# DLRM tower: dense layers of one tile pipelined into the next tile, pick gaps regrouped, and the table-split and one-hot prologue reordered with separate buffers

A Trainium2 kernel in raw Bass, reviewed for correctness before it was run.

## The reference

~~~python
import numpy as np
import jax
import jax.numpy as jnp
def _softmax(x, axis=-1):
    return jax.nn.softmax(x, axis=axis)
def _gelu(x):
    return jax.nn.gelu(x, approximate=True)
def _silu(x):
    return jax.nn.silu(x)
def _sigmoid(x):
    return jax.nn.sigmoid(x)
def _layernorm(x, axis=-1, eps=1e-05):
    m = jnp.mean(x, axis=axis, keepdims=True)
    v = jnp.var(x, axis=axis, keepdims=True)
    return (x - m) / jnp.sqrt(v + eps)
def _scatter_add(tgt, idx, src, axis=0):
    return tgt.at[idx].add(src)
def _segment_sum(src, seg, n):
    return jax.ops.segment_sum(src, seg, n)
kernel_name = 'mk_dlrm_tower_d1_rec_r8_10e807'
def setup_inputs(seed: int=0):
    np.random.seed(seed)
    _w = jnp.asarray
    def _rec_inputs():
        import jax
        import jax.numpy as jnp
        _tk = jax.random.key(seed)
        ids = jnp.stack([jax.random.randint(jax.random.fold_in(_tk, 200 + f), (2048,), 0, v, jnp.int32) for f, v in enumerate([1000, 1250, 1250, 125000, 12500, 12500, 1250, 1000, 12500, 1250, 1250, 1250, 1250, 1250, 12500, 1000, 1000, 1250, 1250, 1250, 12500, 1000, 1250, 1250, 12500, 1000])], axis=1)
        tbl_0 = 0.05 * jax.random.normal(jax.random.fold_in(_tk, 500 + 0), (1000, 128), jnp.float32)
        tbl_1 = 0.05 * jax.random.normal(jax.random.fold_in(_tk, 500 + 1), (1250, 128), jnp.float32)
        tbl_2 = 0.05 * jax.random.normal(jax.random.fold_in(_tk, 500 + 2), (1250, 128), jnp.float32)
        tbl_3 = 0.05 * jax.random.normal(jax.random.fold_in(_tk, 500 + 3), (125000, 128), jnp.float32)
        tbl_4 = 0.05 * jax.random.normal(jax.random.fold_in(_tk, 500 + 4), (12500, 128), jnp.float32)
        tbl_5 = 0.05 * jax.random.normal(jax.random.fold_in(_tk, 500 + 5), (12500, 128), jnp.float32)
        tbl_6 = 0.05 * jax.random.normal(jax.random.fold_in(_tk, 500 + 6), (1250, 128), jnp.float32)
        tbl_7 = 0.05 * jax.random.normal(jax.random.fold_in(_tk, 500 + 7), (1000, 128), jnp.float32)
        tbl_8 = 0.05 * jax.random.normal(jax.random.fold_in(_tk, 500 + 8), (12500, 128), jnp.float32)
        tbl_9 = 0.05 * jax.random.normal(jax.random.fold_in(_tk, 500 + 9), (1250, 128), jnp.float32)
        tbl_10 = 0.05 * jax.random.normal(jax.random.fold_in(_tk, 500 + 10), (1250, 128), jnp.float32)
        tbl_11 = 0.05 * jax.random.normal(jax.random.fold_in(_tk, 500 + 11), (1250, 128), jnp.float32)
        tbl_12 = 0.05 * jax.random.normal(jax.random.fold_in(_tk, 500 + 12), (1250, 128), jnp.float32)
        tbl_13 = 0.05 * jax.random.normal(jax.random.fold_in(_tk, 500 + 13), (1250, 128), jnp.float32)
        tbl_14 = 0.05 * jax.random.normal(jax.random.fold_in(_tk, 500 + 14), (12500, 128), jnp.float32)
        tbl_15 = 0.05 * jax.random.normal(jax.random.fold_in(_tk, 500 + 15), (1000, 128), jnp.float32)
        tbl_16 = 0.05 * jax.random.normal(jax.random.fold_in(_tk, 500 + 16), (1000, 128), jnp.float32)
        tbl_17 = 0.05 * jax.random.normal(jax.random.fold_in(_tk, 500 + 17), (1250, 128), jnp.float32)
        tbl_18 = 0.05 * jax.random.normal(jax.random.fold_in(_tk, 500 + 18), (1250, 128), jnp.float32)
        tbl_19 = 0.05 * jax.random.normal(jax.random.fold_in(_tk, 500 + 19), (1250, 128), jnp.float32)
        tbl_20 = 0.05 * jax.random.normal(jax.random.fold_in(_tk, 500 + 20), (12500, 128), jnp.float32)
        tbl_21 = 0.05 * jax.random.normal(jax.random.fold_in(_tk, 500 + 21), (1000, 128), jnp.float32)
        tbl_22 = 0.05 * jax.random.normal(jax.random.fold_in(_tk, 500 + 22), (1250, 128), jnp.float32)
        tbl_23 = 0.05 * jax.random.normal(jax.random.fold_in(_tk, 500 + 23), (1250, 128), jnp.float32)
        tbl_24 = 0.05 * jax.random.normal(jax.random.fold_in(_tk, 500 + 24), (12500, 128), jnp.float32)
        tbl_25 = 0.05 * jax.random.normal(jax.random.fold_in(_tk, 500 + 25), (1000, 128), jnp.float32)
        _rk = jax.random.fold_in(_tk, 7)
        r_dense_features = -0.000520686 + 1.00062 * jax.random.normal(jax.random.fold_in(_rk, 101), (2048, 128), jnp.float32)
        W_top1 = 0.0405887 * jax.random.normal(jax.random.fold_in(_tk, 801), (607, 512), jnp.float32)
        W_top2 = 0.0441942 * jax.random.normal(jax.random.fold_in(_tk, 802), (512, 256), jnp.float32)
        W_top3 = 0.0625 * jax.random.normal(jax.random.fold_in(_tk, 803), (256, 1), jnp.float32)
        b_top1 = jnp.zeros((512,), jnp.float32)
        b_top2 = jnp.zeros((256,), jnp.float32)
        return (r_dense_features, ids, tbl_0, tbl_1, tbl_2, tbl_3, tbl_4, tbl_5, tbl_6, tbl_7, tbl_8, tbl_9, tbl_10, tbl_11, tbl_12, tbl_13, tbl_14, tbl_15, tbl_16, tbl_17, tbl_18, tbl_19, tbl_20, tbl_21, tbl_22, tbl_23, tbl_24, tbl_25, W_top1, b_top1, W_top2, b_top2, W_top3)
    r_dense_features, ids, tbl_0, tbl_1, tbl_2, tbl_3, tbl_4, tbl_5, tbl_6, tbl_7, tbl_8, tbl_9, tbl_10, tbl_11, tbl_12, tbl_13, tbl_14, tbl_15, tbl_16, tbl_17, tbl_18, tbl_19, tbl_20, tbl_21, tbl_22, tbl_23, tbl_24, tbl_25, W_top1, b_top1, W_top2, b_top2, W_top3 = _rec_inputs()
    def _L0_rec_setup():
        import jax, jax.numpy as jnp
        import numpy as np
        B, F, D = (2048, 26, 128)
        key = jax.random.key(seed)
        k1, k2 = jax.random.split(key)
        dense_features = jax.random.normal(k1, (B, D), dtype=jnp.float32)
        sparse_values = jax.random.normal(k2, (B, F, D), dtype=jnp.float32)
        return {'dense_features': dense_features, 'sparse_values': sparse_values}
    _L0_rec_all = _L0_rec_setup()
    _L0_rec_in = {k: v for k, v in _L0_rec_all.items() if k in ()}
    del _L0_rec_all
    return {'r_dense_features': r_dense_features, 'ids': ids, 'tbl_0': tbl_0, 'tbl_1': tbl_1, 'tbl_2': tbl_2, 'tbl_3': tbl_3, 'tbl_4': tbl_4, 'tbl_5': tbl_5, 'tbl_6': tbl_6, 'tbl_7': tbl_7, 'tbl_8': tbl_8, 'tbl_9': tbl_9, 'tbl_10': tbl_10, 'tbl_11': tbl_11, 'tbl_12': tbl_12, 'tbl_13': tbl_13, 'tbl_14': tbl_14, 'tbl_15': tbl_15, 'tbl_16': tbl_16, 'tbl_17': tbl_17, 'tbl_18': tbl_18, 'tbl_19': tbl_19, 'tbl_20': tbl_20, 'tbl_21': tbl_21, 'tbl_22': tbl_22, 'tbl_23': tbl_23, 'tbl_24': tbl_24, 'tbl_25': tbl_25, 'W_top1': W_top1, 'b_top1': b_top1, 'W_top2': W_top2, 'b_top2': b_top2, 'W_top3': W_top3}
def reference(r_dense_features, ids, tbl_0, tbl_1, tbl_2, tbl_3, tbl_4, tbl_5, tbl_6, tbl_7, tbl_8, tbl_9, tbl_10, tbl_11, tbl_12, tbl_13, tbl_14, tbl_15, tbl_16, tbl_17, tbl_18, tbl_19, tbl_20, tbl_21, tbl_22, tbl_23, tbl_24, tbl_25, W_top1, b_top1, W_top2, b_top2, W_top3):
    import jax
    import jax.numpy as jnp
    def _L0_rec_ref(dense_features, sparse_values):
        import jax, jax.numpy as jnp
        import numpy as np
        B, F, D = (2048, 26, 128)
        sd = jnp.einsum('bfd,bd->bf', sparse_values, dense_features)
        ss = jnp.einsum('bfd,bgd->bfg', sparse_values, sparse_values)
        iu, ju = jnp.triu_indices(F, k=1)
        pairs = ss[:, iu, ju]
        return jnp.concatenate([dense_features, sd, pairs], axis=1)
    e = jnp.stack([tbl_0[ids[:, 0]], tbl_1[ids[:, 1]], tbl_2[ids[:, 2]], tbl_3[ids[:, 3]], tbl_4[ids[:, 4]], tbl_5[ids[:, 5]], tbl_6[ids[:, 6]], tbl_7[ids[:, 7]], tbl_8[ids[:, 8]], tbl_9[ids[:, 9]], tbl_10[ids[:, 10]], tbl_11[ids[:, 11]], tbl_12[ids[:, 12]], tbl_13[ids[:, 13]], tbl_14[ids[:, 14]], tbl_15[ids[:, 15]], tbl_16[ids[:, 16]], tbl_17[ids[:, 17]], tbl_18[ids[:, 18]], tbl_19[ids[:, 19]], tbl_20[ids[:, 20]], tbl_21[ids[:, 21]], tbl_22[ids[:, 22]], tbl_23[ids[:, 23]], tbl_24[ids[:, 24]], tbl_25[ids[:, 25]]], axis=1)
    z = _L0_rec_ref(r_dense_features, e)
    z = z.reshape(z.shape[0], -1)
    h = jnp.concatenate([z, r_dense_features], axis=1)
    h = jnp.maximum(h @ W_top1 + b_top1, 0.0)
    h = jnp.maximum(h @ W_top2 + b_top2, 0.0)
    y = h @ W_top3
    return y
_drawn_inputs = setup_inputs
def setup_inputs(seed=0):
    import zlib
    import numpy as np
    out = dict(_drawn_inputs(seed))
    spreads = {'b_top1': (0.0, 0.1), 'b_top2': (0.0, 0.1)}
    factors = {}
    for name, (base, spread) in spreads.items():
        noise = np.random.default_rng([zlib.crc32(name.encode()), seed]).standard_normal(out[name].shape)
        drawn = base * np.exp(spread * noise) if base else spread * noise
        out[name] = jnp.asarray(drawn.astype(out[name].dtype))
    for name, factor in factors.items():
        out[name] = (out[name] * factor).astype(out[name].dtype)
    return out
~~~

## The kernel before

This version passed the check below.

~~~python
import concourse.bass as bass
from concourse import mybir
from contextlib import ExitStack
F32 = mybir.dt.float32
BF16 = mybir.dt.bfloat16
F16 = mybir.dt.float16
I32 = mybir.dt.int32
ACT = mybir.ActivationFunctionType
ALU = mybir.AluOpType
P = 128
TABLES = 26
VECS = TABLES + 1
SLOTS = 32
SHIFTS = (VECS - 1) // 2
PAIRS = VECS * SHIFTS
VECS_PER_CHUNK = 9
CHUNKS = VECS // VECS_PER_CHUNK
CHUNK = VECS_PER_CHUNK * SHIFTS
QUADS = P // 4
PER_FILL = 4
FILLS = QUADS // PER_FILL
PICKED = [0, 7, 15, 16]
ROWS = 1000
PARTS = 8
ROWS_PER_PART = ROWS // PARTS
SPLIT = 3
GATHERED = [f for f in range(TABLES) if f not in PICKED]
DENSE = len(GATHERED)
ORDER = [*GATHERED, TABLES, *PICKED]
GROUP = 4
GROUPS = [list(range(g, min(g + GROUP, DENSE + 1))) for g in range(0, DENSE + 1, GROUP)]
NG = len(GROUPS)
NP = len(PICKED)
EARLY = 2
TURN_GAPS = (NG + 1) // 2
GAPS = TURN_GAPS + 4
GRAM_GAP, PAIRS_GAP, L1_GAP, L2_GAP = range(TURN_GAPS, GAPS)
PICKS = NP * PARTS * SPLIT
PICK_SHARES = [5] * (TURN_GAPS - 1) + [6, 18, 4, 4]
PICK_SHARES.append(PICKS // 2 - sum(PICK_SHARES))
PICK_AT = [sum((PICK_SHARES * 2)[:k]) for k in range(2 * GAPS + 1)]
def picks_complete(s, *gaps):
    per_table = PARTS * SPLIT
    return [k for g in gaps for k in range(NP)
            if PICK_AT[s * GAPS + g] < (k + 1) * per_table <= PICK_AT[s * GAPS + g + 1]]
SPLIT_ORDER = [(k, a) for k0 in range(0, NP, 2) for a in range(SPLIT) for k in range(k0, min(k0 + 2, NP))]
TAKEN_ORDER = [(k, a) for k, a in SPLIT_ORDER if a < SPLIT - 1]
def pair_rows():
    rows = []
    for v in range(VECS):
        for k in range(1, SHIFTS + 1):
            a, b = sorted((ORDER[v], ORDER[(v + k) % VECS]))
            if b == TABLES:
                rows.append(P + a)
            else:
                rows.append(P + TABLES + a * TABLES - a * (a + 1) // 2 + b - a - 1)
    return rows
def dlrm_tower(nc, dense, ids, picked_ids, tables, w1_pairs, w1_dense, b1, w2, b2, w3, eye, row_of, out):
    B = dense.shape[0]
    TILES = B // P
    ROUNDS = TILES // 2
    WIDE = 2 * P
    H1, H2 = w2.shape
    M1, M2 = H1 // P, H2 // P
    dense_v = dense.rearrange("(p t) d -> p t d", t=TILES)
    ids_v = ids.rearrange("(p t) f -> p t f", t=TILES)
    out_v = out.rearrange("b o -> o b")
    ctx = ExitStack()
    with ctx:
        def sb(name, shape, dt=F32):
            return ctx.enter_context(nc.sbuf_tensor(name, shape, dt))
        def pb(name, shape):
            return ctx.enter_context(nc.psum_tensor(name, shape, F32))
        def sem(name):
            return ctx.enter_context(nc.semaphore(name))
        ident = sb("ident", [P, P])
        rowid = sb("rowid", [ROWS_PER_PART, PARTS])
        w1p = sb("w1p", [CHUNK, CHUNKS, H1])
        w1d2 = sb("w1d2", [P, 2, H1])
        w1d = sb("w1d", [P, H1])
        w2s = sb("w2s", [P, M1, H2])
        w3s = sb("w3s", [P, M2])
        b1s = sb("b1s", [P, M1])
        b2s = sb("b2s", [P, M2])
        idx = [sb(f"idx{s}", [P, TABLES], I32) for s in range(2)]
        rows = [sb(f"rows{s}", [P, DENSE + 1, P]) for s in range(2)]
        vecs = [sb(f"vecs{s}", [P, P, SLOTS]) for s in range(2)]
        blocks = sb("blocks", [P, QUADS, VECS])
        dots = sb("dots", [P, VECS + SHIFTS, SLOTS])
        packed = sb("packed", [P, PAIRS])
        pairs = sb("pairs", [CHUNK, CHUNKS, P])
        h1 = sb("h1", [P, M1, P])
        h2 = sb("h2", [P, M2, P])
        y = sb("y", [1, P, TILES])
        idb = sb("idb", [ROWS_PER_PART, NP, WIDE], I32)
        idh = sb("idh", [ROWS_PER_PART, NP, WIDE], F16)
        onehot = [sb(f"onehot{k}", [ROWS_PER_PART, PARTS, WIDE], BF16) for k in range(NP)]
        parts = [sb(f"parts{k}", [ROWS_PER_PART, PARTS, SPLIT, P], BF16) for k in range(NP)]
        picks = sb("picks", [P, NP, WIDE])
        left = [onehot[k][:, :, :].bitcast(F32) for k in range(NP)]
        shifted = dots[:, :, :].rearrange("p a b -> p (a b)")
        shifted = bass.AP(tensor=shifted.tensor, offset=shifted.offset + SLOTS,
                          ap=[list(shifted.ap[0]), [SLOTS + 1, VECS], [SLOTS, SHIFTS]])
        turned = [pb(f"turned{b}", [P, GROUP, P]) for b in range(2)]
        gram = [pb(f"gram{b}", [P, 512]) for b in range(2)]
        picked = [pb(f"picked{b}", [P, 512]) for b in range(2)]
        small = pb("small", [P, 512])
        pre1 = pb("pre1", [P, M1, P])
        pairs_ps = small[0:CHUNK, 0:CHUNKS * P].rearrange("p (c s) -> p c s", c=CHUNKS)
        pre2 = small[:, 0:M2 * P].rearrange("p (m s) -> p m s", m=M2)
        y_ps = small[0:1, CHUNKS * P:(CHUNKS + 1) * P]
        eye_landed = sem("eye_landed")
        rowid_landed = sem("rowid_landed")
        weights_landed = sem("weights_landed")
        table_landed = [sem(f"table_landed{k}") for k in range(NP)]
        part_split = sem("part_split")
        part_taken = sem("part_taken")
        early_ids_landed = sem("early_ids_landed")
        late_ids_landed = sem("late_ids_landed")
        ids_cast = sem("ids_cast")
        onehot_ready = [sem(f"onehot_ready{k}") for k in range(NP)]
        picked_full = [sem(f"picked_full{b}") for b in range(2)]
        picked_kept = [sem(f"picked_kept{b}") for b in range(2)]
        placed = sem("placed")
        idx_landed = [sem(f"idx_landed{s}") for s in range(2)]
        dense_landed = [sem(f"dense_landed{s}") for s in range(2)]
        rows_landed = [[sem(f"rows_landed{s}_{g}") for g in range(NG)] for s in range(2)]
        rows_used = [sem(f"rows_used{s}") for s in range(2)]
        gathers_begun = sem("gathers_begun")
        w1d_summed = sem("w1d_summed")
        pads_zeroed = sem("pads_zeroed")
        turned_full = [sem(f"turned_full{b}") for b in range(2)]
        turned_kept = [sem(f"turned_kept{b}") for b in range(2)]
        gram_full = [sem(f"gram_full{b}") for b in range(2)]
        gram_kept = [sem(f"gram_kept{b}") for b in range(2)]
        dots_ready = sem("dots_ready")
        packed_ready = sem("packed_ready")
        pairs_full = sem("pairs_full")
        pairs_kept = sem("pairs_kept")
        pre1_full = sem("pre1_full")
        h1_ready = sem("h1_ready")
        pre2_full = sem("pre2_full")
        h2_ready = sem("h2_ready")
        y_full = sem("y_full")
        y_kept = sem("y_kept")
        stored = sem("stored")
        WEIGHT_DMAS = 6
        PICK_USES = [(NP + 1) // 2, NP // 2]
        LATE = NP - EARLY
        def load_picked_ids(eng, first, last, r, landed):
            src = picked_ids[first:last, r, :]
            src = bass.AP(tensor=src.tensor, offset=src.offset, ap=[[0, ROWS_PER_PART]] + [list(a) for a in src.ap])
            eng.dma_start(idb[:, first:last, :], src).then_inc(landed, 16)
        block = ctx.enter_context(nc.Block())
        @block.sync
        def _(sp):
            def load_tile(i, s):
                sp.wait_ge(rows_used[s], i + 1)
                sp.dma_start(idx[s][:, :], ids_v[:, i * 2 + s, :]).then_inc(idx_landed[s], 16)
                sp.dma_start(rows[s][:, DENSE, :], dense_v[:, i * 2 + s, :]).then_inc(dense_landed[s], 16)
            def load_table(k):
                src = tables[PICKED[k]].rearrange("(p c) d -> p c d", c=PARTS)
                sp.dma_start(left[k], src).then_inc(table_landed[k], 16)
            def round_(i, builds_early):
                sp.wait_ge(onehot_ready[NP - 1], i + 1)
                load_picked_ids(sp, EARLY, NP, i + 1, late_ids_landed)
                load_tile(i + 1, 0)
                load_tile(i + 1, 1)
                if builds_early:
                    sp.wait_ge(onehot_ready[EARLY - 1], i + 2)
                    load_picked_ids(sp, 0, EARLY, i + 2, early_ids_landed)
            load_table(0)
            load_tile(0, 0)
            for k in range(1, NP):
                load_table(k)
            sp.dma_start(rowid[:, :], row_of).then_inc(rowid_landed, 16)
            load_picked_ids(sp, 0, EARLY, 0, early_ids_landed)
            load_picked_ids(sp, EARLY, NP, 0, late_ids_landed)
            sp.dma_start(ident[:, :], eye).then_inc(eye_landed, 16)
            load_tile(0, 1)
            sp.dma_start(w1d2[:, :, :], w1_dense.rearrange("(a p) n -> p a n", a=2)).then_inc(weights_landed, 16)
            sp.dma_start(w1p[:, :, :], w1_pairs.rearrange("(c p) n -> p c n", c=CHUNKS)).then_inc(weights_landed, 16)
            sp.dma_start(w2s[:, :, :], w2.rearrange("(c p) n -> p c n", p=P)).then_inc(weights_landed, 16)
            with nc.allow_non_contiguous_dma(reason="a few hundred words, once"):
                sp.dma_start(b1s[:, :], b1.rearrange("(c p) -> p c", p=P)).then_inc(weights_landed, 16)
                sp.dma_start(b2s[:, :], b2.rearrange("(c p) -> p c", p=P)).then_inc(weights_landed, 16)
                sp.dma_start(w3s[:, :], w3.rearrange("(c p) o -> p (c o)", p=P)).then_inc(weights_landed, 16)
            sp.wait_ge(onehot_ready[EARLY - 1], 1)
            load_picked_ids(sp, 0, EARLY, 1, early_ids_landed)
            with sp.Fori(0, ROUNDS - 2) as i:
                round_(i, True)
            round_(ROUNDS - 2, False)
            sp.wait_ge(y_kept, 1 + TILES)
            sp.dma_start(out_v, y[:, :, :].rearrange("o p t -> o (p t)")).then_inc(stored, 16)
            sp.wait_ge(stored, 16)
        @block.gpsimd
        def _(pool):
            for free in (*rows_used, *turned_kept, *gram_kept, *picked_kept, dots_ready, y_kept):
                pool.sem_inc(free, 1)
            with pool.Fori(0, ROUNDS) as i:
                for s in range(2):
                    pool.wait_ge(idx_landed[s], (i + 1) * 16)
                    pool.sem_inc(gathers_begun, 1)
                    for g, group in enumerate(GROUPS):
                        for v in group:
                            if v != DENSE:
                                f = ORDER[v]
                                pool.indirect_dma_start(
                                    rows[s][:, v, :], None, tables[f],
                                    bass.IndirectOffsetOnAxis(ap=idx[s][:, f:f + 1], axis=0),
                                ).then_inc(rows_landed[s][g], 16)
        def keep_turned(eng, copy, i, s, bank):
            for g, group in enumerate(GROUPS):
                r = s * NG + g
                if r % 2 == bank:
                    eng.wait_ge(turned_full[bank], i * NG + (r // 2 + 1))
                    dst = vecs[s][:, :, group[0]:group[-1] + 1].rearrange("p (q j) v -> p v j q", j=4)
                    src = turned[bank][:, 0:len(group), :].rearrange("p v (j q) -> p v j q", j=4)
                    copy(dst, src).then_inc(turned_kept[bank], 1)
        def keep_gram(eng, copy, i, s, quadrants):
            for n in range(FILLS):
                eng.wait_ge(gram_full[n % 2], i * FILLS + (s * FILLS // 2 + n // 2 + 1))
                if n == 0:
                    eng.wait_ge(dots_ready, i * 2 + (1 + s))
                for j in quadrants:
                    src = gram[n % 2][32 * j:32 * j + 32, 0:PER_FILL * 4 * VECS]
                    src = src.rearrange("p (q j v) -> p q j v", j=4, v=VECS)[:, :, j, :]
                    last = copy(blocks[32 * j:32 * j + 32, n * PER_FILL:(n + 1) * PER_FILL, :], src)
                last.then_inc(gram_kept[n % 2], 1)
        @block.scalar
        def _(act):
            for k, a in SPLIT_ORDER:
                if a == 0:
                    act.wait_ge(table_landed[k], 16)
                else:
                    act.wait_ge(part_taken, TAKEN_ORDER.index((k, a - 1)) + 1)
                nc.scalar.copy(parts[k][:, :, a, :], left[k]).then_inc(part_split, 1)
            def keep_picked(k, n):
                b = k % 2
                act.wait_ge(picked_full[b], n * PICK_USES[b] + (k // 2 + 1))
                if not (isinstance(n, int) and n == 0):
                    act.wait_ge(placed, n * 2)
                nc.scalar.copy(picks[:, k, :], picked[b][:, 0:WIDE]).then_inc(picked_kept[b], 1)
            def round_(i, picks_next):
                def place(s):
                    dst = vecs[s][:, :, DENSE + 1:VECS].rearrange("p (q j) v -> p v j q", j=4)
                    src = picks[:, :, s * P:(s + 1) * P].rearrange("p v (j q) -> p v j q", j=4)
                    nc.scalar.copy(dst, src).then_inc(placed, 1)
                for s in range(2):
                    keep_turned(act, nc.scalar.copy, i, s, 1)
                    if s == 0:
                        for b in range(2):
                            act.wait_ge(picked_kept[b], i * PICK_USES[b] + (1 + PICK_USES[b]))
                        place(0)
                    if picks_next:
                        for k in picks_complete(s, *range(TURN_GAPS)):
                            keep_picked(k, i + 1)
                    keep_gram(act, nc.scalar.copy, i, s, (0, 1))
                    if s == 0:
                        place(1)
                    if picks_next:
                        for k in picks_complete(s, GRAM_GAP):
                            keep_picked(k, i + 1)
                    act.wait_ge(dots_ready, i * 2 + (1 + s + 1))
                    nc.scalar.copy(packed[:, :].rearrange("p (v k) -> p v k", k=SHIFTS),
                                   shifted).then_inc(packed_ready, 1)
                    act.wait_ge(pairs_full, i * 2 + (s + 1))
                    nc.scalar.copy(pairs[:, :, :], pairs_ps).then_inc(pairs_kept, 1)
                    act.wait_ge(pre1_full, i * 2 + (s + 1))
                    for m in range(M1):
                        nc.scalar.activation(h1[:, m, :], pre1[:, m, :], ACT.Relu,
                                             bias=b1s[:, m:m + 1]).then_inc(h1_ready, 1)
                    if picks_next:
                        for k in picks_complete(s, PAIRS_GAP, L1_GAP):
                            keep_picked(k, i + 1)
                    act.wait_ge(pre2_full, i * 2 + (s + 1))
                    for m in range(M2):
                        nc.scalar.activation(h2[:, m, :], pre2[:, m, :], ACT.Relu,
                                             bias=b2s[:, m:m + 1]).then_inc(h2_ready, 1)
                    if picks_next:
                        for k in picks_complete(s, L2_GAP):
                            keep_picked(k, i + 1)
                    act.wait_ge(y_full, i * 2 + (s + 1))
                    nc.scalar.copy(y[:, :, bass.ds(i * 2 + s, 1)],
                                   y_ps.rearrange("o (p t) -> o p t", t=1)).then_inc(y_kept, 1)
            for k in range(NP):
                keep_picked(k, 0)
            act.wait_ge(weights_landed, 16 * WEIGHT_DMAS)
            with act.Fori(0, ROUNDS - 1) as i:
                round_(i, True)
            round_(ROUNDS - 1, False)
        @block.vector
        def _(dve):
            for s in range(2):
                nc.vector.memset(vecs[s][:, :, VECS:SLOTS], 0.0).then_inc(pads_zeroed, 1)
            def take(k, a):
                dve.wait_ge(part_split, SPLIT_ORDER.index((k, a)) + 1)
                nc.vector.tensor_tensor(left[k], left[k], parts[k][:, :, a, :],
                                        ALU.subtract).then_inc(part_taken, 1)
            def build(k, n, landed, casts):
                dve.wait_ge(landed, n * 16 + 16)
                if isinstance(n, int) and n == 0:
                    dve.wait_ge(part_split, SPLIT_ORDER.index((k, SPLIT - 1)) + 1)
                else:
                    b = k % 2
                    dve.wait_ge(picked_full[b], (n - 1) * PICK_USES[b] + (k // 2 + 1))
                nc.vector.tensor_copy(idh[:, k, :], idb[:, k, :]).then_inc(ids_cast, 1)
                dve.wait_ge(ids_cast, casts + 1)
                for c in range(PARTS):
                    last = nc.vector.tensor_scalar(onehot[k][:, c, :], idh[:, k, :], rowid[:, c:c + 1], None,
                                                   ALU.is_equal)
                last.then_inc(onehot_ready[k], 1)
            def round_(i, picks_next, builds_early):
                for s in range(2):
                    keep_turned(dve, nc.vector.tensor_copy, i, s, 0)
                    keep_gram(dve, nc.vector.tensor_copy, i, s, (2, 3))
                    for b in range(2):
                        dve.wait_ge(gram_kept[b], i * (2 * FILLS) + (1 + (s + 1) * FILLS))
                    by_vec = blocks[:, :, :].rearrange("p q v -> p v q")
                    nc.vector.transpose(dots[:, 0:VECS, :], by_vec)
                    nc.vector.transpose(dots[:, VECS:VECS + SHIFTS, :], by_vec[:, 0:SHIFTS, :]).then_inc(dots_ready, 1)
                    if s == 0 and picks_next:
                        for k in range(EARLY, NP):
                            build(k, i + 1, late_ids_landed, i * NP + (NP + EARLY + k - EARLY))
                    if s == 1 and builds_early:
                        for k in range(EARLY):
                            build(k, i + 2, early_ids_landed, i * NP + (NP + EARLY + LATE + k))
            for at, (k, a) in enumerate(TAKEN_ORDER):
                take(k, a)
                if at == 0:
                    dve.wait_ge(rowid_landed, 16)
                if a == SPLIT - 2 and k % 2 and k > 1:
                    for done in (k - 3, k - 2):
                        build(done, 0, early_ids_landed if done < EARLY else late_ids_landed, done)
            for k in range((NP - 1) // 2 * 2 - (2 if NP % 2 else 0), NP):
                build(k, 0, early_ids_landed if k < EARLY else late_ids_landed, k)
            dve.wait_ge(weights_landed, 16 * WEIGHT_DMAS)
            nc.vector.tensor_tensor(w1d[:, :], w1d2[:, 0, :], w1d2[:, 1, :], ALU.add).then_inc(w1d_summed, 1)
            for k in range(EARLY):
                build(k, 1, early_ids_landed, NP + k)
            with dve.Fori(0, ROUNDS - 2) as i:
                round_(i, True, True)
            round_(ROUNDS - 2, True, False)
            round_(ROUNDS - 1, False, False)
        @block.tensor
        def _(pe):
            def pick(n, first, last):
                for at in range(first, last):
                    k, (c, a) = at // (PARTS * SPLIT), divmod(at % (PARTS * SPLIT), SPLIT)
                    b = k % 2
                    begins, ends = at % (PARTS * SPLIT) == 0, (at + 1) % (PARTS * SPLIT) == 0
                    if begins:
                        pe.wait_ge(onehot_ready[k], n + 1)
                        pe.wait_ge(picked_kept[b], n * PICK_USES[b] + (1 + k // 2))
                    product = nc.tensor.matmul(picked[b][:, 0:WIDE], parts[k][:, c, a, :], onehot[k][:, c, :],
                                               start=begins, stop=ends)
                    if ends:
                        product.then_inc(picked_full[b], 1)
            def round_(i, picks_next):
                for s in range(2):
                    def gap(g):
                        if picks_next:
                            pick(i + 1, PICK_AT[s * GAPS + g], PICK_AT[s * GAPS + g + 1])
                    for g, group in enumerate(GROUPS):
                        r = s * NG + g
                        n = sum(v != DENSE for v in group)
                        if n:
                            pe.wait_ge(rows_landed[s][g], i * (16 * n) + 16 * n)
                        if DENSE in group:
                            pe.wait_ge(dense_landed[s], i * 16 + 16)
                        pe.wait_ge(turned_kept[r % 2], i * NG + (1 + r // 2))
                        for k, v in enumerate(group):
                            last = nc.tensor.transpose(turned[r % 2][:, k, :], rows[s][:, v, :], ident[:, :])
                        last.then_inc(turned_full[r % 2], 1)
                        if g % 2 or g == NG - 1:
                            gap(g // 2)
                    for b in range(2):
                        used = len([r for r in range((s + 1) * NG) if r % 2 == b])
                        pe.wait_ge(turned_kept[b], i * NG + (1 + used))
                    pe.wait_ge(placed, i * 2 + (s + 1))
                    four = vecs[s][:, :, :].rearrange("p (q j) v -> p q j v", j=4)
                    for n in range(FILLS):
                        pe.wait_ge(gram_kept[n % 2], i * (2 * FILLS) + (1 + s * FILLS + n // 2 * 2))
                        for k in range(PER_FILL):
                            q = n * PER_FILL + k
                            last = nc.tensor.matmul(
                                gram[n % 2][:, k * 4 * VECS:(k + 1) * 4 * VECS],
                                four[:, q, :, :].rearrange("p j v -> p (j v)"), four[:, q, :, 0:VECS],
                                start=True, stop=True)
                            if q == 0:
                                last.then_inc(rows_used[s], 1)
                        last.then_inc(gram_full[n % 2], 1)
                    gap(GRAM_GAP)
                    pe.wait_ge(packed_ready, i * 2 + (s + 1))
                    pe.wait_ge(y_kept, i * 2 + (1 + s))
                    for c in range(CHUNKS):
                        last = nc.tensor.transpose(pairs_ps[:, c, :], packed[:, c * CHUNK:(c + 1) * CHUNK], ident[:, :])
                    last.then_inc(pairs_full, 1)
                    gap(PAIRS_GAP)
                    pe.wait_ge(pairs_kept, i * 2 + (s + 1))
                    dense_t = vecs[s][:, :, DENSE].rearrange("p (q j) -> p j q", j=4)
                    for m in range(M1):
                        nc.tensor.matmul(pre1[:, m, :], w1d[:, m * P:(m + 1) * P], dense_t,
                                         start=True, stop=False)
                        for c in range(CHUNKS):
                            last = nc.tensor.matmul(pre1[:, m, :], w1p[:, c, m * P:(m + 1) * P], pairs[:, c, :],
                                                    start=False, stop=(c == CHUNKS - 1))
                    last.then_inc(pre1_full, 1)
                    gap(L1_GAP)
                    for m in range(M2):
                        for c in range(M1):
                            if m == 0:
                                pe.wait_ge(h1_ready, i * (2 * M1) + (s * M1 + c + 1))
                            last = nc.tensor.matmul(pre2[:, m, :], w2s[:, c, m * P:(m + 1) * P], h1[:, c, :],
                                                    start=(c == 0), stop=(c == M1 - 1))
                    last.then_inc(pre2_full, 1)
                    gap(L2_GAP)
                    pe.wait_ge(h2_ready, i * (2 * M2) + (s + 1) * M2)
                    for c in range(M2):
                        last = nc.tensor.matmul(y_ps, w3s[:, c:c + 1], h2[:, c, :], start=(c == 0), stop=(c == M2 - 1))
                    last.then_inc(y_full, 1)
            pick(0, 0, PICKS)
            pe.wait_ge(eye_landed, 16)
            pe.wait_ge(weights_landed, 16 * WEIGHT_DMAS)
            pe.wait_ge(w1d_summed, 1)
            pe.wait_ge(pads_zeroed, 2)
            with pe.Fori(0, ROUNDS - 1) as i:
                round_(i, True)
            round_(ROUNDS - 1, False)
def kernel(**inputs):
    import numpy as _np
    import concourse.bacc as _bacc
    from concourse import mybir as _mybir
    from concourse.bass_utils import run_bass_kernel_spmd as _run
    x = {name: _np.asarray(a) for name, a in inputs.items()}
    w1 = x["W_top1"]
    given = {"dense": x["r_dense_features"], "ids": x["ids"]}
    given |= {f"table{f}": x[f"tbl_{f}"] for f in range(TABLES)}
    rounds = x["ids"].shape[0] // (2 * P)
    given["picked_ids"] = x["ids"][:, PICKED].reshape(P, rounds, 2, NP).transpose(3, 1, 2, 0).reshape(NP, rounds, 2 * P)
    given |= {"w1_pairs": w1[_np.array(pair_rows())],
              "w1_dense": _np.concatenate([w1[:P], w1[-P:]]),
              "b1": x["b_top1"], "w2": x["W_top2"], "b2": x["b_top2"], "w3": x["W_top3"],
              "eye": _np.eye(P, dtype=_np.float32),
              "row_of": _np.arange(ROWS, dtype=_np.float32).reshape(ROWS_PER_PART, PARTS)}
    nc = _bacc.Bacc("TRN2", target_bir_lowering=False, num_devices=1)
    aps, arrays = {}, {}
    for name, a in given.items():
        a = _np.ascontiguousarray(a)
        arrays[f"in_{name}"] = a
        aps[name] = nc.dram_tensor(f"in_{name}", a.shape, _mybir.dt.from_np(a.dtype), kind="ExternalInput").ap()
    out = nc.dram_tensor("out_y", (x["ids"].shape[0], 1), _mybir.dt.float32, kind="ExternalOutput").ap()
    dlrm_tower(nc, aps["dense"], aps["ids"], aps["picked_ids"], [aps[f"table{f}"] for f in range(TABLES)], aps["w1_pairs"],
               aps["w1_dense"], aps["b1"], aps["w2"], aps["b2"], aps["w3"], aps["eye"], aps["row_of"],
               out)
    r = _run(nc, [arrays], core_ids=[0])
    return r.results[0]["out_y"]
~~~

## The change

The change delays the three dense layers of a tile into the following tile, so that TensorE works on transposes and Gram products while ScalarE evacuates. The one-hot pick matmuls for the next round are spread over four gaps per tile to fill the remaining idle time. In the prologue, the fp32 remainders of the picked tables get their own `left` buffers instead of sharing storage with `onehot`. The one-hot builds can then start as soon as the ids land and alternate with the bf16 splitting steps.

~~~diff
--- before.py
+++ after.py
@@ -31,13 +31,14 @@
 GROUPS = [list(range(g, min(g + GROUP, DENSE + 1))) for g in range(0, DENSE + 1, GROUP)]
 NG = len(GROUPS)
 NP = len(PICKED)
 EARLY = 2
-TURN_GAPS = (NG + 1) // 2
-GAPS = TURN_GAPS + 4
-GRAM_GAP, PAIRS_GAP, L1_GAP, L2_GAP = range(TURN_GAPS, GAPS)
+L1_GAP, TURN_GAP, PLACE_GAP, GRAM_GAP = range(4)
+GAPS = 4
+TURN_GAP_AFTER = 1
+L2_AFTER = 3
 PICKS = NP * PARTS * SPLIT
-PICK_SHARES = [5] * (TURN_GAPS - 1) + [6, 18, 4, 4]
+PICK_SHARES = [7, 6, 12]
 PICK_SHARES.append(PICKS // 2 - sum(PICK_SHARES))
 PICK_AT = [sum((PICK_SHARES * 2)[:k]) for k in range(2 * GAPS + 1)]
 def picks_complete(s, *gaps):
     per_table = PARTS * SPLIT
@@ -96,9 +97,9 @@
         idh = sb("idh", [ROWS_PER_PART, NP, WIDE], F16)
         onehot = [sb(f"onehot{k}", [ROWS_PER_PART, PARTS, WIDE], BF16) for k in range(NP)]
         parts = [sb(f"parts{k}", [ROWS_PER_PART, PARTS, SPLIT, P], BF16) for k in range(NP)]
         picks = sb("picks", [P, NP, WIDE])
-        left = [onehot[k][:, :, :].bitcast(F32) for k in range(NP)]
+        left = [sb(f"left{k}", [ROWS_PER_PART, PARTS, P]) for k in range(NP)]
         shifted = dots[:, :, :].rearrange("p a b -> p (a b)")
         shifted = bass.AP(tensor=shifted.tensor, offset=shifted.offset + SLOTS,
                           ap=[list(shifted.ap[0]), [SLOTS + 1, VECS], [SLOTS, SHIFTS]])
         turned = [pb(f"turned{b}", [P, GROUP, P]) for b in range(2)]
@@ -159,23 +160,23 @@
                 sp.dma_start(idx[s][:, :], ids_v[:, i * 2 + s, :]).then_inc(idx_landed[s], 16)
                 sp.dma_start(rows[s][:, DENSE, :], dense_v[:, i * 2 + s, :]).then_inc(dense_landed[s], 16)
             def load_table(k):
                 src = tables[PICKED[k]].rearrange("(p c) d -> p c d", c=PARTS)
-                sp.dma_start(left[k], src).then_inc(table_landed[k], 16)
+                sp.dma_start(left[k][:, :, :], src).then_inc(table_landed[k], 16)
             def round_(i, builds_early):
                 sp.wait_ge(onehot_ready[NP - 1], i + 1)
                 load_picked_ids(sp, EARLY, NP, i + 1, late_ids_landed)
                 load_tile(i + 1, 0)
                 load_tile(i + 1, 1)
                 if builds_early:
                     sp.wait_ge(onehot_ready[EARLY - 1], i + 2)
                     load_picked_ids(sp, 0, EARLY, i + 2, early_ids_landed)
+            load_tile(0, 0)
             load_table(0)
-            load_tile(0, 0)
+            sp.dma_start(rowid[:, :], row_of).then_inc(rowid_landed, 16)
+            load_picked_ids(sp, 0, EARLY, 0, early_ids_landed)
             for k in range(1, NP):
                 load_table(k)
-            sp.dma_start(rowid[:, :], row_of).then_inc(rowid_landed, 16)
-            load_picked_ids(sp, 0, EARLY, 0, early_ids_landed)
             load_picked_ids(sp, EARLY, NP, 0, late_ids_landed)
             sp.dma_start(ident[:, :], eye).then_inc(eye_landed, 16)
             load_tile(0, 1)
             sp.dma_start(w1d2[:, :, :], w1_dense.rearrange("(a p) n -> p a n", a=2)).then_inc(weights_landed, 16)
@@ -189,14 +190,14 @@
             load_picked_ids(sp, 0, EARLY, 1, early_ids_landed)
             with sp.Fori(0, ROUNDS - 2) as i:
                 round_(i, True)
             round_(ROUNDS - 2, False)
-            sp.wait_ge(y_kept, 1 + TILES)
+            sp.wait_ge(y_kept, TILES)
             sp.dma_start(out_v, y[:, :, :].rearrange("o p t -> o (p t)")).then_inc(stored, 16)
             sp.wait_ge(stored, 16)
         @block.gpsimd
         def _(pool):
-            for free in (*rows_used, *turned_kept, *gram_kept, *picked_kept, dots_ready, y_kept):
+            for free in (*rows_used, *turned_kept, *gram_kept, *picked_kept, dots_ready):
                 pool.sem_inc(free, 1)
             with pool.Fori(0, ROUNDS) as i:
                 for s in range(2):
                     pool.wait_ge(idx_landed[s], (i + 1) * 16)
@@ -233,76 +234,84 @@
                 if a == 0:
                     act.wait_ge(table_landed[k], 16)
                 else:
                     act.wait_ge(part_taken, TAKEN_ORDER.index((k, a - 1)) + 1)
-                nc.scalar.copy(parts[k][:, :, a, :], left[k]).then_inc(part_split, 1)
+                nc.scalar.copy(parts[k][:, :, a, :], left[k][:, :, :]).then_inc(part_split, 1)
             def keep_picked(k, n):
                 b = k % 2
                 act.wait_ge(picked_full[b], n * PICK_USES[b] + (k // 2 + 1))
                 if not (isinstance(n, int) and n == 0):
                     act.wait_ge(placed, n * 2)
                 nc.scalar.copy(picks[:, k, :], picked[b][:, 0:WIDE]).then_inc(picked_kept[b], 1)
-            def round_(i, picks_next):
-                def place(s):
-                    dst = vecs[s][:, :, DENSE + 1:VECS].rearrange("p (q j) v -> p v j q", j=4)
-                    src = picks[:, :, s * P:(s + 1) * P].rearrange("p v (j q) -> p v j q", j=4)
-                    nc.scalar.copy(dst, src).then_inc(placed, 1)
+            def place(i, s):
+                dst = vecs[s][:, :, DENSE + 1:VECS].rearrange("p (q j) v -> p v j q", j=4)
+                src = picks[:, :, s * P:(s + 1) * P].rearrange("p v (j q) -> p v j q", j=4)
+                nc.scalar.copy(dst, src).then_inc(placed, 1)
+            def relu_h1(tiles):
+                act.wait_ge(pre1_full, tiles + 1)
+                for m in range(M1):
+                    nc.scalar.activation(h1[:, m, :], pre1[:, m, :], ACT.Relu,
+                                         bias=b1s[:, m:m + 1]).then_inc(h1_ready, 1)
+            def relu_h2(tiles):
+                act.wait_ge(pre2_full, tiles + 1)
+                for m in range(M2):
+                    nc.scalar.activation(h2[:, m, :], pre2[:, m, :], ACT.Relu,
+                                         bias=b2s[:, m:m + 1]).then_inc(h2_ready, 1)
+            def keep_y(tiles):
+                act.wait_ge(y_full, tiles + 1)
+                nc.scalar.copy(y[:, :, bass.ds(tiles, 1)],
+                               y_ps.rearrange("o (p t) -> o p t", t=1)).then_inc(y_kept, 1)
+            def round_(i, first, picks_next):
+                def keep_complete(s, *gaps):
+                    if picks_next:
+                        for k in picks_complete(s, *gaps):
+                            keep_picked(k, i + 1)
                 for s in range(2):
+                    has_last = s == 1 or not first
+                    last_tile = i * 2 + (s - 1)
+                    if has_last:
+                        relu_h1(last_tile)
                     keep_turned(act, nc.scalar.copy, i, s, 1)
+                    if has_last:
+                        relu_h2(last_tile)
+                    keep_complete(s, L1_GAP, TURN_GAP)
                     if s == 0:
                         for b in range(2):
                             act.wait_ge(picked_kept[b], i * PICK_USES[b] + (1 + PICK_USES[b]))
-                        place(0)
-                    if picks_next:
-                        for k in picks_complete(s, *range(TURN_GAPS)):
-                            keep_picked(k, i + 1)
+                        place(i, 0)
+                    keep_complete(s, PLACE_GAP)
                     keep_gram(act, nc.scalar.copy, i, s, (0, 1))
                     if s == 0:
-                        place(1)
-                    if picks_next:
-                        for k in picks_complete(s, GRAM_GAP):
-                            keep_picked(k, i + 1)
+                        place(i, 1)
+                    if has_last:
+                        keep_y(last_tile)
                     act.wait_ge(dots_ready, i * 2 + (1 + s + 1))
                     nc.scalar.copy(packed[:, :].rearrange("p (v k) -> p v k", k=SHIFTS),
                                    shifted).then_inc(packed_ready, 1)
+                    keep_complete(s, GRAM_GAP)
                     act.wait_ge(pairs_full, i * 2 + (s + 1))
                     nc.scalar.copy(pairs[:, :, :], pairs_ps).then_inc(pairs_kept, 1)
-                    act.wait_ge(pre1_full, i * 2 + (s + 1))
-                    for m in range(M1):
-                        nc.scalar.activation(h1[:, m, :], pre1[:, m, :], ACT.Relu,
-                                             bias=b1s[:, m:m + 1]).then_inc(h1_ready, 1)
-                    if picks_next:
-                        for k in picks_complete(s, PAIRS_GAP, L1_GAP):
-                            keep_picked(k, i + 1)
-                    act.wait_ge(pre2_full, i * 2 + (s + 1))
-                    for m in range(M2):
-                        nc.scalar.activation(h2[:, m, :], pre2[:, m, :], ACT.Relu,
-                                             bias=b2s[:, m:m + 1]).then_inc(h2_ready, 1)
-                    if picks_next:
-                        for k in picks_complete(s, L2_GAP):
-                            keep_picked(k, i + 1)
-                    act.wait_ge(y_full, i * 2 + (s + 1))
-                    nc.scalar.copy(y[:, :, bass.ds(i * 2 + s, 1)],
-                                   y_ps.rearrange("o (p t) -> o p t", t=1)).then_inc(y_kept, 1)
             for k in range(NP):
                 keep_picked(k, 0)
             act.wait_ge(weights_landed, 16 * WEIGHT_DMAS)
-            with act.Fori(0, ROUNDS - 1) as i:
-                round_(i, True)
-            round_(ROUNDS - 1, False)
+            round_(0, True, True)
+            with act.Fori(1, ROUNDS - 1) as i:
+                round_(i, False, True)
+            round_(ROUNDS - 1, False, False)
+            relu_h1(TILES - 1)
+            relu_h2(TILES - 1)
+            keep_y(TILES - 1)
         @block.vector
         def _(dve):
             for s in range(2):
                 nc.vector.memset(vecs[s][:, :, VECS:SLOTS], 0.0).then_inc(pads_zeroed, 1)
             def take(k, a):
                 dve.wait_ge(part_split, SPLIT_ORDER.index((k, a)) + 1)
-                nc.vector.tensor_tensor(left[k], left[k], parts[k][:, :, a, :],
+                nc.vector.tensor_tensor(left[k][:, :, :], left[k][:, :, :], parts[k][:, :, a, :],
                                         ALU.subtract).then_inc(part_taken, 1)
             def build(k, n, landed, casts):
                 dve.wait_ge(landed, n * 16 + 16)
-                if isinstance(n, int) and n == 0:
-                    dve.wait_ge(part_split, SPLIT_ORDER.index((k, SPLIT - 1)) + 1)
-                else:
+                if not (isinstance(n, int) and n == 0):
                     b = k % 2
                     dve.wait_ge(picked_full[b], (n - 1) * PICK_USES[b] + (k // 2 + 1))
                 nc.vector.tensor_copy(idh[:, k, :], idb[:, k, :]).then_inc(ids_cast, 1)
                 dve.wait_ge(ids_cast, casts + 1)
@@ -324,17 +333,14 @@
                             build(k, i + 1, late_ids_landed, i * NP + (NP + EARLY + k - EARLY))
                     if s == 1 and builds_early:
                         for k in range(EARLY):
                             build(k, i + 2, early_ids_landed, i * NP + (NP + EARLY + LATE + k))
-            for at, (k, a) in enumerate(TAKEN_ORDER):
-                take(k, a)
-                if at == 0:
-                    dve.wait_ge(rowid_landed, 16)
-                if a == SPLIT - 2 and k % 2 and k > 1:
-                    for done in (k - 3, k - 2):
-                        build(done, 0, early_ids_landed if done < EARLY else late_ids_landed, done)
-            for k in range((NP - 1) // 2 * 2 - (2 if NP % 2 else 0), NP):
+            dve.wait_ge(rowid_landed, 16)
+            for k in range(NP):
                 build(k, 0, early_ids_landed if k < EARLY else late_ids_landed, k)
+                for at, step in enumerate(TAKEN_ORDER):
+                    if at * NP // len(TAKEN_ORDER) == k:
+                        take(*step)
             dve.wait_ge(weights_landed, 16 * WEIGHT_DMAS)
             nc.vector.tensor_tensor(w1d[:, :], w1d2[:, 0, :], w1d2[:, 1, :], ALU.add).then_inc(w1d_summed, 1)
             for k in range(EARLY):
                 build(k, 1, early_ids_landed, NP + k)
@@ -355,13 +361,41 @@
                     product = nc.tensor.matmul(picked[b][:, 0:WIDE], parts[k][:, c, a, :], onehot[k][:, c, :],
                                                start=begins, stop=ends)
                     if ends:
                         product.then_inc(picked_full[b], 1)
-            def round_(i, picks_next):
+            def layer1(tiles, s):
+                pe.wait_ge(pairs_kept, tiles + 1)
+                dense_t = vecs[s][:, :, DENSE].rearrange("p (q j) -> p j q", j=4)
+                for m in range(M1):
+                    nc.tensor.matmul(pre1[:, m, :], w1d[:, m * P:(m + 1) * P], dense_t,
+                                     start=True, stop=False)
+                    for c in range(CHUNKS):
+                        last = nc.tensor.matmul(pre1[:, m, :], w1p[:, c, m * P:(m + 1) * P], pairs[:, c, :],
+                                                start=False, stop=(c == CHUNKS - 1))
+                last.then_inc(pre1_full, 1)
+            def layer2(tiles):
+                for m in range(M2):
+                    for c in range(M1):
+                        if m == 0:
+                            pe.wait_ge(h1_ready, tiles * M1 + (c + 1))
+                        last = nc.tensor.matmul(pre2[:, m, :], w2s[:, c, m * P:(m + 1) * P], h1[:, c, :],
+                                                start=(c == 0), stop=(c == M1 - 1))
+                last.then_inc(pre2_full, 1)
+            def layer3(tiles):
+                pe.wait_ge(h2_ready, tiles * M2 + M2)
+                for c in range(M2):
+                    last = nc.tensor.matmul(y_ps, w3s[:, c:c + 1], h2[:, c, :], start=(c == 0), stop=(c == M2 - 1))
+                last.then_inc(y_full, 1)
+            def round_(i, first, picks_next):
                 for s in range(2):
+                    has_last = s == 1 or not first
+                    last_tile = i * 2 + (s - 1)
                     def gap(g):
                         if picks_next:
                             pick(i + 1, PICK_AT[s * GAPS + g], PICK_AT[s * GAPS + g + 1])
+                    gap(L1_GAP)
+                    if has_last:
+                        layer1(last_tile, 1 - s)
                     for g, group in enumerate(GROUPS):
                         r = s * NG + g
                         n = sum(v != DENSE for v in group)
                         if n:
@@ -371,10 +405,13 @@
                         pe.wait_ge(turned_kept[r % 2], i * NG + (1 + r // 2))
                         for k, v in enumerate(group):
                             last = nc.tensor.transpose(turned[r % 2][:, k, :], rows[s][:, v, :], ident[:, :])
                         last.then_inc(turned_full[r % 2], 1)
-                        if g % 2 or g == NG - 1:
-                            gap(g // 2)
+                        if g == TURN_GAP_AFTER:
+                            gap(TURN_GAP)
+                        if g == L2_AFTER and has_last:
+                            layer2(last_tile)
+                    gap(PLACE_GAP)
                     for b in range(2):
                         used = len([r for r in range((s + 1) * NG) if r % 2 == b])
                         pe.wait_ge(turned_kept[b], i * NG + (1 + used))
                     pe.wait_ge(placed, i * 2 + (s + 1))
@@ -389,45 +426,29 @@
                                 start=True, stop=True)
                             if q == 0:
                                 last.then_inc(rows_used[s], 1)
                         last.then_inc(gram_full[n % 2], 1)
+                    if has_last:
+                        layer3(last_tile)
                     gap(GRAM_GAP)
                     pe.wait_ge(packed_ready, i * 2 + (s + 1))
-                    pe.wait_ge(y_kept, i * 2 + (1 + s))
+                    if has_last:
+                        pe.wait_ge(y_kept, i * 2 + s)
                     for c in range(CHUNKS):
                         last = nc.tensor.transpose(pairs_ps[:, c, :], packed[:, c * CHUNK:(c + 1) * CHUNK], ident[:, :])
                     last.then_inc(pairs_full, 1)
-                    gap(PAIRS_GAP)
-                    pe.wait_ge(pairs_kept, i * 2 + (s + 1))
-                    dense_t = vecs[s][:, :, DENSE].rearrange("p (q j) -> p j q", j=4)
-                    for m in range(M1):
-                        nc.tensor.matmul(pre1[:, m, :], w1d[:, m * P:(m + 1) * P], dense_t,
-                                         start=True, stop=False)
-                        for c in range(CHUNKS):
-                            last = nc.tensor.matmul(pre1[:, m, :], w1p[:, c, m * P:(m + 1) * P], pairs[:, c, :],
-                                                    start=False, stop=(c == CHUNKS - 1))
-                    last.then_inc(pre1_full, 1)
-                    gap(L1_GAP)
-                    for m in range(M2):
-                        for c in range(M1):
-                            if m == 0:
-                                pe.wait_ge(h1_ready, i * (2 * M1) + (s * M1 + c + 1))
-                            last = nc.tensor.matmul(pre2[:, m, :], w2s[:, c, m * P:(m + 1) * P], h1[:, c, :],
-                                                    start=(c == 0), stop=(c == M1 - 1))
-                    last.then_inc(pre2_full, 1)
-                    gap(L2_GAP)
-                    pe.wait_ge(h2_ready, i * (2 * M2) + (s + 1) * M2)
-                    for c in range(M2):
-                        last = nc.tensor.matmul(y_ps, w3s[:, c:c + 1], h2[:, c, :], start=(c == 0), stop=(c == M2 - 1))
-                    last.then_inc(y_full, 1)
             pick(0, 0, PICKS)
             pe.wait_ge(eye_landed, 16)
             pe.wait_ge(weights_landed, 16 * WEIGHT_DMAS)
             pe.wait_ge(w1d_summed, 1)
             pe.wait_ge(pads_zeroed, 2)
-            with pe.Fori(0, ROUNDS - 1) as i:
-                round_(i, True)
-            round_(ROUNDS - 1, False)
+            round_(0, True, True)
+            with pe.Fori(1, ROUNDS - 1) as i:
+                round_(i, False, True)
+            round_(ROUNDS - 1, False, False)
+            layer1(TILES - 1, 1)
+            layer2(TILES - 1)
+            layer3(TILES - 1)
 def kernel(**inputs):
     import numpy as _np
     import concourse.bacc as _bacc
     from concourse import mybir as _mybir
~~~

## The check

The check is the build for the chip, then a run in the instruction-level simulator with its race detector on. The run must end, and the outputs must be finite and agree with the reference within bounds. The ways it can end:

A. it passes
B. a data race: two accesses to the same memory (SBUF, PSUM or DRAM) that nothing orders, a PSUM bank conflict among them
C. a semaphore race: a wait that different increments can meet, or an increment or clear that is not ordered with a wait and can change what the wait sees
D. deadlock or hang: instructions wait on each other for ever, whether the build finds the cycle, the simulator stops, or the run times out
E. NaN or inf turns up in an output or on the way
F. wrong values: finite, but they differ from the reference by more than the check allows
G. a read of memory that was never written or still holds another tile's data, or an access out of bounds
H. the build refuses the kernel: no space, an operand or instruction that the hardware rules do not allow, or a check of the builder such as low-precision accumulation
I. the chip stops the program with an error

## The review, before the run

**Space.** The four `left` tensors add 4 × 4096 B per partition. The SBUF total comes to about 164 KB of roughly 208 KiB usable. PSUM still takes eight banks: two each of `turned`, `gram` and `picked`, plus `small` and `pre1`.

**`parts`, least trusted.** ScalarE writes it with `nc.scalar.copy(parts[k][:, :, a, :], left[k][:, :, :])` and increments `part_split`. TensorE reads it in `pick` as the stationary operand. `pick` waits only on `onehot_ready[k]` and `picked_kept[b]`.

In the old version `build(k, 0, ...)` began with a wait on `part_split` for `(k, SPLIT - 1)`. Hence `onehot_ready[k]` also meant that all three splits of table k were written. That wait looks like protection for the `onehot`/`left` alias, and it went away with the alias. `pick` gained nothing in exchange.

Traced for k = 0: VectorE runs `build(0, 0)` and raises `onehot_ready[0]`; only afterwards does it run `take(0, 0)`. Split (0,1) waits for that take, and split (0,2) waits for `take(0, 1)`, which follows `build(1, 0)`. TensorE, released by `onehot_ready[0]`, reads a = 0, 1, 2 at c = 0 in its first three matmuls.

- The a = 0 read has no ordering against ScalarE's write.
- The a = 1 and a = 2 slices are normally still unwritten, hence NaN.
- `picked_kept[0] >= 1` is met by GpSimd's initial increment, so it gives no order with ScalarE.

Table 0's DMA is queued before `rowid` and the ids, and the build needs nine VectorE instructions. The a = 0 copy has therefore probably run by then, so the first pick matmul is an unordered read after a write. If it has not, unwritten bytes are read, and ScalarE's later write is unordered with that read.

**`placed` and the new gaps.** `PICK_AT` is [0, 7, 13, 25, 48, 55, 61, 73, 96]. Table 0 completes at 24, inside (13, 25], so `picks_complete(0, PLACE_GAP)` gives k = 0. ScalarE calls `place(i, 0)`, then `keep_complete(s, PLACE_GAP)`, then `keep_gram`, and only then `place(i, 1)`.

`keep_picked(0, i + 1)` waits `placed >= 2(i + 1)`. In round 0 the count is 1, and only `place` on this same queue raises it. ScalarE would block for ever. The old shares put this completion after `place(1)`. This is a second fault, but it lies in the main round, after the prologue picks.

**Split chain.** `TAKEN_ORDER` has eight steps, two after each build. The `part_split` and `part_taken` counts match their indices. Nothing in the prologue makes a cycle. `left` is ordered from DMA to ScalarE to VectorE and back.

**`small` bank.**
- `layer2` overwrites `pairs_ps` only after `layer1` waited for `pairs_kept`.
- `layer3` waits for both `h2_ready` increments, so reads of `pre2` are over.
- The next pair transposes wait `y_kept >= i * 2 + s`, which equals `last_tile + 1`.
- `y_kept` lost its initial increment, and the final wait became `TILES`; 16 increments reach it.
- No accumulation groups overlap in the bank.

**`pre1`, `h1`, `h2`, `pairs`.** Each is written again only after a count that follows its last read. The tail calls cover tile 15.

**`vecs`.** `layer1(last_tile, 1 - s)` reads the dense column of the other slot before this tile's transposes. `place` writes columns 23 to 26, not column 22. Column 22 of that slot is rewritten only in the next tile.

**`dots`, `packed`, `blocks`.** The order around them still holds through `dots_ready`, `gram_kept`, `packed_ready` and `pairs_full`.

**ids and `onehot`.** Reloads wait for the builds. Builds with n ≥ 1 wait for `picked_full`. The first build no longer touches shared storage.

**Loops.** Round 0 is peeled, `Fori(1, ROUNDS - 1)` covers rounds 1 to 6, and round 7 is peeled. `i * 2 - 1` is at least 1 in the loop.

**Numerics.** The arithmetic is unchanged.

The unordered `parts` read comes first in time; the `placed` hang follows if the run gets that far.

A 0.02, B 0.68, C 0.02, D 0.13, E 0.07, F 0.01, G 0.06, H 0.01, I 0.00

Forecast: B

## The result

The version read memory that it had not written, or went out of bounds.

~~~text
RuntimeError: Attempt to read data for sbuf tensor parts0 (id: 34) accessed memory that's uninitialized
~~~

## The repair

A later version passed the same check. Against the failing version:

~~~diff
--- before.py
+++ after.py
@@ -273,15 +273,14 @@
                     keep_turned(act, nc.scalar.copy, i, s, 1)
                     if has_last:
                         relu_h2(last_tile)
-                    keep_complete(s, L1_GAP, TURN_GAP)
                     if s == 0:
                         for b in range(2):
                             act.wait_ge(picked_kept[b], i * PICK_USES[b] + (1 + PICK_USES[b]))
                         place(i, 0)
-                    keep_complete(s, PLACE_GAP)
                     keep_gram(act, nc.scalar.copy, i, s, (0, 1))
                     if s == 0:
                         place(i, 1)
+                    keep_complete(s, L1_GAP, TURN_GAP, PLACE_GAP)
                     if has_last:
                         keep_y(last_tile)
                     act.wait_ge(dots_ready, i * 2 + (1 + s + 1))
@@ -352,12 +351,14 @@
         def _(pe):
             def pick(n, first, last):
                 for at in range(first, last):
-                    k, (c, a) = at // (PARTS * SPLIT), divmod(at % (PARTS * SPLIT), SPLIT)
+                    k, (a, c) = at // (PARTS * SPLIT), divmod(at % (PARTS * SPLIT), PARTS)
                     b = k % 2
                     begins, ends = at % (PARTS * SPLIT) == 0, (at + 1) % (PARTS * SPLIT) == 0
                     if begins:
                         pe.wait_ge(onehot_ready[k], n + 1)
                         pe.wait_ge(picked_kept[b], n * PICK_USES[b] + (1 + k // 2))
+                    if c == 0 and isinstance(n, int) and n == 0:
+                        pe.wait_ge(part_split, SPLIT_ORDER.index((k, a)) + 1)
                     product = nc.tensor.matmul(picked[b][:, 0:WIDE], parts[k][:, c, a, :], onehot[k][:, c, :],
                                                start=begins, stop=ends)
                     if ends:
~~~

## Which parts matter

Each of these was run through the same check:

- the repair without its part at lines 276 to 276 (from `keep_complete(s, L1_GAP, TURN_GAP)`) of the failing version: passed the check
- the repair without its part at lines 355 to 355 (from `k, (c, a) = at // (PARTS * SPLIT), divmod(at % (PARTS * SPLIT), SPLIT)`) of the failing version: passed the check
- only the part of the repair at lines 361 to 361 (from `product = nc.tensor.matmul(picked[b][:, 0:WIDE], parts[k][:, c, a, :],`) of the failing version: deadlocked ("DeadlockException: Deadlock detected! / simulate(): machine quiescent with 45 timeline(s) still parked — deadlock: /   core 0 I-1351: parked on DeviceAcquire { device: Engine { engine: PE, component: WAIT_STAGE }, role: OTHER, parts: DeviceParts { mask: 65535, mode: 0 } }")
- the repair without its part at lines 281 to 281 (from `keep_complete(s, PLACE_GAP)`) of the failing version: deadlocked ("DeadlockException: Deadlock detected! / simulate(): machine quiescent with 45 timeline(s) still parked — deadlock: /   core 0 I-1363: parked on DeviceAcquire { device: Engine { engine: PE, component: WAIT_STAGE }, role: OTHER, parts: DeviceParts { mask: 65535, mode: 0 } }")
- the repair without its part at lines 285 to 285 (from `if has_last:`) of the failing version: deadlocked ("DeadlockException: Deadlock detected! / simulate(): machine quiescent with 52 timeline(s) still parked — deadlock: /   core 0 I-1397: parked on DeviceAcquire { device: Engine { engine: PE, component: WAIT_STAGE }, role: OTHER, parts: DeviceParts { mask: 65535, mode: 0 } }")
- only the part of the repair at lines 276 to 276 (from `keep_complete(s, L1_GAP, TURN_GAP)`) of the failing version: read memory that it had not written, or went out of bounds, as before

## Why

The run stopped on `parts0`: TensorE read SBUF that ScalarE had not yet written.

**Why nothing held TensorE back.** `pick(0, 0, PICKS)` begins table 0 with two waits, `onehot_ready[k]` and `picked_kept[b]`. GpSimd's initial increment meets the second.

Before the change, the first wait also covered `parts`. `build(k, 0, ...)` waited for `part_split` of `(k, SPLIT - 1)`, so `onehot_ready[k]` followed all three splits of table k. The new `left` buffers removed the sharing with `onehot`. The wait was dropped with it, and `pick` received no wait in its place.

**Order of events.** On VectorE, `build(0, 0)` raises `onehot_ready[0]` before `take(0, 0)` runs. ScalarE's copy for split (0,1) waits for that take. The copy for (0,2) waits for `take(0, 1)`, which follows `build(1, 0)`.

TensorE uses `(c, a) = divmod(..., SPLIT)`, so its first three matmuls read slices 0, 1 and 2 at c = 0. Slice 1 is needed one matmul after the release, but it is written only after a subtract and a copy of 1024 elements per partition each. The message names no slice, so the evidence does not settle which read tripped first.

**The cure.** The inserted lines `if c == 0 and isinstance(n, int) and n == 0:` and `pe.wait_ge(part_split, SPLIT_ORDER.index((k, a)) + 1)` hold each slice's first use until its copy has completed. ScalarE raises `part_split` in `SPLIT_ORDER`, so the count identifies the slice. Later rounds need no wait, because `parts` is never rewritten. This restores the missing order; it does not merely silence the check.

**A second fault behind it.** With only that wait added, the run deadlocked. `PICK_AT` is [0, 7, 13, 25, 48, 55, 61, 73, 96], and table 0 completes at 24, in `PLACE_GAP` of s = 0.

On ScalarE the code order in round 0 is `place(i, 0)`, `keep_complete(s, PLACE_GAP)`, `keep_gram`, `place(i, 1)`. The second of these calls `keep_picked(0, 1)`, which waits for `placed >= 2`. The count is 1, and the holder, `place(i, 1)`, comes later in the same queue. ScalarE therefore waits for itself. TensorE then starves on `gram_kept`.

The repair removes that early call and keeps the completed picks after `place(i, 1)`. Leaving the early call in deadlocked.

Leaving the new call out also deadlocked. Table 0 is then never kept for round 1. TensorE's pick 48 waits for `picked_kept[0] >= 4`, and the count stays at 1 + 2 = 3.

**Parts not needed.** No table completes in `L1_GAP` or `TURN_GAP`, so removing `keep_complete(s, L1_GAP, TURN_GAP)` changes nothing. The swap to `(a, c)` only reorders the products; with the old order, `c == 0` still covers the first use of every slice. The repair passed without either one. Dropping both together was not run.

## On a chip

Yes. By the Trainium skill's "Trainium Architecture — The Big Picture", engines run in parallel and are ordered only by semaphores, so TensorE would multiply whatever bytes lay in `parts0` and round 0's picks could be wrong or NaN. By the code, ScalarE's wait on its own later `place(i, 1)` would then hang the chip as well. No chip run is shown.

## The review in hindsight

The review named the cause exactly, including the removed `part_split` wait and the chain through `take(0, 0)`, but it chose B and gave G 0.06.

The review wrote "The a = 0 copy has therefore probably run by then, so the first pick matmul is an unordered read after a write." The message names no slice, so it does not refute that sentence. The step that went wrong is the forecast drawn from it: that the simulator would report the missing order on slice 0 before it reached a read of unwritten bytes.

Its own bullet above that says slices 1 and 2 are "normally still unwritten, hence NaN". In the code, slice 1's copy depends on `take(0, 0)`, which comes on VectorE after the instruction whose increment releases TensorE. Slice 2 also depends on `build(1, 0)`. The second and third matmuls were thus almost certain to read unwritten memory, which is G in its plainest form. The review carried that finding towards B, and towards E through "hence NaN", instead of G.

Its second finding was right: by the code, the `placed` self-wait accounts for the two part runs that deadlocked with the early call left in.

## What to carry to other kernels

When a change gives aliased data its own buffer and drops the wait that guarded the alias, list every consumer that relied on that wait indirectly. Here `onehot_ready` had also meant "`parts` is written", and TensorE needed a direct wait on `part_split`. When work is moved between gaps, recompute which gap each completion falls in, and check that no engine then waits for an increment that comes later in its own queue.
